# A change to a kernel

A Trainium2 kernel in raw Bass for eight cores. Each change is traced through the code before it is run; then its result is given, and at the end why.

## The inputs

From the reference program:

~~~python
kernel_name = 'mk_seq_postln_d1_jaxref_1024_6555d8'
def setup_inputs(seed: int = 0):
    np.random.seed(seed)
    _w = jnp.asarray
    def _L0_attn_setup():
        import jax, jax.numpy as jnp
        import numpy as np
        B, S, D, H = (2, 2048, 1024, 16)
        HD = D // H
        key = jax.random.key(seed)
        k1, k2, k3 = jax.random.split(key, 3)
        x = jax.random.normal(k1, (B, S, D), dtype=jnp.float32)
        c_attn_kernel = 0.02 * jax.random.normal(k2, (3 * D, D), dtype=jnp.float32)
        c_attn_bias = jnp.zeros((3 * D,), dtype=jnp.float32)
        c_proj_kernel = 0.02 * jax.random.normal(k3, (D, D), dtype=jnp.float32)
        c_proj_bias = jnp.zeros((D,), dtype=jnp.float32)
        return {'hidden_states': x, 'c_attn_kernel': c_attn_kernel, 'c_attn_bias': c_attn_bias, 'c_proj_kernel': c_proj_kernel, 'c_proj_bias': c_proj_bias}
    _L0_attn_in = _L0_attn_setup()
    def _L0_ffn_setup():
        import jax, jax.numpy as jnp
        import numpy as np
        N_EMBD = 1024
        N_STATE = 4096
        key = jax.random.key(seed)
        k_x, k_w1, k_b1, k_w2, k_b2 = jax.random.split(key, 5)
        x = jax.random.normal(k_x, (4, 2048, N_EMBD), dtype=jnp.float32)
        w1 = jax.random.normal(k_w1, (N_EMBD, N_STATE), dtype=jnp.float32) * (1.0 / np.sqrt(N_EMBD))
        b1 = jax.random.normal(k_b1, (N_STATE,), dtype=jnp.float32) * 0.02
        w2 = jax.random.normal(k_w2, (N_STATE, N_EMBD), dtype=jnp.float32) * (1.0 / np.sqrt(N_STATE))
        b2 = jax.random.normal(k_b2, (N_EMBD,), dtype=jnp.float32) * 0.02
        return {'x': x, 'w1': w1, 'b1': b1, 'w2': w2, 'b2': b2}
    _L0_ffn_in = _L0_ffn_setup()
    _d = {
        "L0_attn_hidden_states": _L0_attn_in["hidden_states"],
        "L0_attn_c_attn_kernel": _L0_attn_in["c_attn_kernel"],
        "L0_attn_c_attn_bias": _L0_attn_in["c_attn_bias"],
        "L0_attn_c_proj_kernel": _L0_attn_in["c_proj_kernel"],
        "L0_attn_c_proj_bias": _L0_attn_in["c_proj_bias"],
        "L0_ffn_w1": _L0_ffn_in["w1"],
        "L0_ffn_b1": _L0_ffn_in["b1"],
        "L0_ffn_w2": _L0_ffn_in["w2"],
        "L0_ffn_b2": _L0_ffn_in["b2"],
    }
    _x0 = _d["L0_attn_hidden_states"]
    _d["L0_attn_hidden_states"] = jax.random.normal(jax.random.fold_in(jax.random.key(seed), 1), (8, 4096, 1024), dtype=_x0.dtype)
    del _x0
    return _d
~~~

## The kernel

This version passes the check below.

~~~python
import numpy as np
import ml_dtypes
from collections import deque
import concourse.bass as bass
import concourse.mybir as mybir
from concourse.bass_utils import run_bass_kernel_spmd
F32 = mybir.dt.float32
BF16 = mybir.dt.bfloat16
AF = mybir.ActivationFunctionType
ALU = mybir.AluOpType
AX = mybir.AxisListType
S = 4096
D = 1024
FF = 4096
NPAIR = 8
NG = 8
QB = 512
NKT = 32
TB = 256
NB = S // TB
EPS = 1e-5
class Lane:
    def __init__(self, nc, eng, name):
        self.eng = eng
        self.sem = nc.alloc_semaphore("s_" + name)
        self.count = 0
        self.items = []
        self.fuse = name in ("act", "dve")
    def put(self, emit, *after, mark=True):
        if mark:
            self.count += 1
        self.items.append((emit, after, (self.sem, 1) if mark else None))
        return (self.sem, self.count) if mark else None
    def dma(self, slot, out, in_, *after):
        slot.value += 16
        self.items.append(
            (lambda e=self.eng: e.dma_start(out=out, in_=in_), after, (slot.sem, 16))
        )
        return (slot.sem, slot.value)
    def run(self):
        seen = {}
        for emit, after, inc in self.items:
            waits = {}
            for tok in after:
                if tok is None:
                    continue
                sem, val = tok
                if seen.get(sem, 0) >= val:
                    continue
                waits[sem] = max(waits.get(sem, 0), val)
            for sem, val in waits.items():
                seen[sem] = val
            todo = list(waits.items())
            held = todo.pop() if (todo and self.fuse) else None
            for sem, val in todo:
                self.eng.wait_ge(sem, val)
            done = emit()
            first, last = done if isinstance(done, tuple) else (done, done)
            if held is not None:
                first.wait_op(held[0], held[1], "sem-ge")
            if inc is not None:
                last.then_inc(inc[0], inc[1])
class Slot:
    def __init__(self, nc, name):
        self.sem = nc.alloc_semaphore("d_" + name)
        self.value = 0
def build_nc():
    nc = bass.Bass("TRN2", target_bir_lowering=False)
    def din(name, shape):
        return nc.dram_tensor(name, shape, F32, kind="ExternalInput").ap()
    x_d = din("x", [S, D])
    xb_d = din("xb", [NG, 128, 8 * QB])
    wqk_d = din("wqk", [NPAIR, 128, 2048])
    wv_d = din("wv", [4, 128, 2048])
    wp_d = din("wp", [D, D])
    w1_d = din("w1", [D, FF])
    w2_d = din("w2", [FF, D])
    bqk_d = din("bqk", [128, 16])
    bv_d = din("bv", [1, D])
    bp_d = din("bp", [1, D])
    b1_d = din("b1", [128, 32])
    b2_d = din("b2", [1, D])
    out_d = nc.dram_tensor("out", [S, D], F32, kind="ExternalOutput").ap()
    attn_d = nc.dram_tensor("attn_s", [128, NPAIR, S], BF16, kind="Internal").ap()
    den_d = nc.dram_tensor("den_s", [3, 1024], F32, kind="Internal").ap()
    rec_d = nc.dram_tensor("rec_s", [3, 1024], F32, kind="Internal").ap()
    idb_d = nc.inline_tensor(np.eye(128, dtype=np.float32).astype(ml_dtypes.bfloat16), "idb")
    tri = (np.arange(128)[None, :] >= np.arange(128)[:, None]).astype(np.float32)
    tri_d = nc.inline_tensor(tri.astype(ml_dtypes.bfloat16), "tri")
    def sb(name, cols, dt, parts=128):
        return nc.alloc_sbuf_tensor(name, [parts, cols], dt).ap()
    idb = sb("idb_s", 128, BF16)
    tri_s = sb("tri_s", 128, BF16)
    ones = sb("ones", 128, BF16)
    bqk = sb("bqk_s", 16, F32)
    b1 = sb("b1_s", 32, F32)
    stat = sb("stat", 512, F32)
    cb = sb("cb", 64, F32)
    wide = sb("wide", 64, F32)
    lnst = sb("lnst", 256, F32)
    cexp = sb("cexp", 4, F32)
    bvb = sb("bvb", D, F32)
    wpT = sb("wpT", 8 * 1024, BF16)
    bigA = sb("xT", 8 * S, BF16)
    bigB = sb("qkv", 4 * S + 2 * 32 * 260, BF16)
    bigC = sb("work", 27 * 1024, BF16)
    xT = bigA
    w1 = bigA
    q2 = [bigB[:, S * i : S * i + S] for i in range(2)]
    k2 = [bigB[:, 2 * S + S * i : 2 * S + S * i + S] for i in range(2)]
    va = [bigB[:, 4 * S + 8320 * i : 4 * S + 8320 * i + 8320] for i in range(2)]
    w2 = bigB[:, 0 : 32 * 1024]
    c_at = [0]
    def cut(cols, dt=BF16):
        n = cols * (2 if dt == F32 else 1)
        a = bigC[:, c_at[0] : c_at[0] + n]
        c_at[0] += n
        assert c_at[0] <= 27 * 1024, c_at[0]
        return a.bitcast(F32) if dt == F32 else a
    wqk = [cut(2048) for _ in range(2)]
    wv = [cut(2048) for _ in range(2)]
    pbuf = [cut(1024) for _ in range(5)]
    attU = [cut(1024, F32) for _ in range(3)]
    rb = [cut(1024, F32) for _ in range(2)]
    attC = [cut(512) for _ in range(2)]
    sq = [cut(512) for _ in range(2)]
    c_at[0] = 0
    xbuf = [cut(2048, F32) for _ in range(3)]
    atb = [cut(2048) for _ in range(2)]
    x2T = [cut(2048) for _ in range(2)]
    x2b = cut(2048)
    hbuf = [cut(TB) for _ in range(4)]
    bpb = cut(D, F32)
    b2b = cut(D, F32)
    PS = nc.alloc_psum_tensor("ps", [128, 4096], F32).ap()
    def bank(i):
        return PS[:, 512 * i : 512 * i + 512]
    pe = Lane(nc, nc.tensor, "pe")
    act = Lane(nc, nc.scalar, "act")
    dve = Lane(nc, nc.vector, "dve")
    pool = Lane(nc, nc.gpsimd, "pool")
    sp = Lane(nc, nc.sync, "sp")
    t, v, sc, gp = nc.tensor, nc.vector, nc.scalar, nc.gpsimd
    slots = {}
    def slot(name):
        if name not in slots:
            slots[name] = Slot(nc, name)
        return slots[name]
    ld_x = [None] * NG
    ld_qk = {}
    ld_v = {}
    ld_qk[0] = pool.dma(slot("wqk0"), wqk[0], wqk_d[0])
    ld_x[0] = pool.dma(slot("x0"), xT.rearrange("p (f g c) -> p f g c", f=8, g=NG)[:, :, 0, :],
                       xb_d[0].rearrange("p (f c) -> p f c", f=8))
    ld_v[0] = pool.dma(slot("wv0"), wv[0], wv_d[0])
    for g in range(1, NG):
        ld_x[g] = pool.dma(slot(f"x{g}"), xT.rearrange("p (f g c) -> p f g c", f=8, g=NG)[:, :, g, :],
                           xb_d[g].rearrange("p (f c) -> p f c", f=8))
        if g == 1:
            ld_qk[1] = pool.dma(slot("wqk1"), wqk[1], wqk_d[1])
    ld_v[1] = pool.dma(slot("wv1"), wv[1], wv_d[1])
    ld_wp = pool.dma(slot("wp"), wpT.rearrange("p (k c) -> p k c", k=8),
                     wp_d.rearrange("(k p) c -> p k c", p=128))
    ld_bqk = sp.dma(slot("bqk"), bqk, bqk_d)
    ld_tri = sp.dma(slot("tri"), tri_s, tri_d.ap())
    ld_bv = sp.dma(slot("bv"), bvb, bv_d.broadcast_to([128, D]))
    ld_idb = sp.dma(slot("idb"), idb, idb_d.ap())
    ld_b1 = sp.dma(slot("b1"), b1, b1_d)
    t_ones = dve.put(lambda: v.memset(ones, 1.0))
    t_va = [dve.put(lambda i=i: v.memset(
        va[i].rearrange("p (a c) -> p a c", c=65)[:, :, 64:65], 1.0)) for i in range(2)]
    t_cexp = dve.put(lambda: v.memset(cexp, -0.5))
    gb_free = [None, None]
    gb_next = [0]
    def gbank():
        i = gb_next[0]
        gb_next[0] = 1 - i
        return i
    t_qk = {}
    t_cb = {}
    t_v = {}
    wqk_done = {}
    wv_done = {}
    q2_done = {}
    va_done = {}
    sq_free = [None, None]
    sq_next = [0]
    t_rd = {}
    t_kmn = {}
    def qk_steps(p, qi, g):
        st = {}
        w = wqk[p % 2]
        def step(fc):
            def go():
                if fc == 0:
                    st["b"] = gbank()
                b = st["b"]
                last = fc == 7
                tok = pe.put(
                    lambda: t.matmul(
                        bank(4 + b),
                        w[:, 1024 * qi + 128 * fc : 1024 * qi + 128 * fc + 128],
                        xT[:, S * fc + QB * g : S * fc + QB * g + QB],
                        start=fc == 0, stop=last),
                    *((gb_free[b], ld_qk[p], ld_x[g]) if fc == 0 else ()), mark=last)
                if last:
                    dst = (q2 if qi == 0 else k2)[p % 2][:, QB * g : QB * g + QB]
                    ev = dve.put(
                        lambda: v.tensor_scalar(
                            dst, bank(4 + b), bqk[:, 8 * qi + p : 8 * qi + p + 1], None, ALU.add),
                        tok, ld_bqk, q2_done.get(p - 2))
                    gb_free[b] = ev
                    t_qk[p, qi, g] = ev
                    wqk_done[p] = tok
            return go
        return [(1.0, step(fc)) for fc in range(8)]
    def norm_steps(p, qi, g):
        def square():
            i = sq_next[0]
            sq_next[0] = 1 - i
            src = (q2 if qi == 0 else k2)[p % 2][:, QB * g : QB * g + QB]
            tsq = dve.put(lambda: v.tensor_mul(sq[i], src, src), t_qk[p, qi, g], sq_free[i])
            st["i"], st["t"] = i, tsq
        def summed():
            i, b = st["i"], gbank()
            tok = pe.put(lambda: t.matmul(bank(4 + b), ones, sq[i], start=True, stop=True),
                         st["t"], t_ones, gb_free[b])
            sq_free[i] = tok
            c = 16 * p + 8 * qi + g
            ev = dve.put(lambda: v.reduce_max(stat[:, c : c + 1], bank(4 + b), axis=AX.X), tok)
            gb_free[b] = ev
            t_rd[p, qi, g] = ev
        st = {}
        return square, summed
    def bound(p, g):
        kc = 16 * p + 8 + g
        qc = 16 * p + g
        m = 128 + 8 * p + g
        if g == 0:
            t_kmn[p, g] = dve.put(
                lambda: v.tensor_scalar_mul(stat[:, m : m + 1], stat[:, kc : kc + 1], -0.0625),
                t_rd[p, 1, g])
        else:
            t_kmn[p, g] = dve.put(
                lambda: v.scalar_tensor_tensor(
                    stat[:, m : m + 1], stat[:, kc : kc + 1], -0.0625, stat[:, m - 1 : m],
                    ALU.mult, ALU.min),
                t_rd[p, 1, g], t_kmn[p, g - 1])
        t_cb[p, g] = dve.put(
            lambda: v.scalar_tensor_tensor(
                cb[:, 8 * p + g : 8 * p + g + 1], stat[:, qc : qc + 1], -0.0625,
                stat[:, m : m + 1], ALU.mult, ALU.add),
            t_kmn[p, g], t_rd[p, 0, g])
    def qk_block(p, g):
        sq0, sm0 = norm_steps(p, 0, g)
        sq1, sm1 = norm_steps(p, 1, g)
        def fin():
            sm1()
            bound(p, g)
        out = qk_steps(p, 0, g)
        out.append((0.0, sq0))
        kst = qk_steps(p, 1, g)
        out += kst[:6]
        out.append((1.0, sm0))
        out += kst[6:]
        out.append((0.0, sq1))
        return out, [(1.0, fin)]
    def v_steps(vp, a):
        st = {}
        w = wv[vp % 2]
        def step(h):
            def go():
                if h == 0:
                    st["b"] = gbank()
                b = st["b"]
                tok = None
                for fc in (2 * h, 2 * h + 1):
                    last = fc == 7
                    tok = pe.put(
                        lambda fc=fc, last=last: t.matmul(
                            bank(4 + b)[:, 0:256],
                            xT[:, S * fc + 128 * a : S * fc + 128 * a + 128],
                            w[:, 256 * fc : 256 * fc + 256],
                            start=fc == 0, stop=last),
                        *((gb_free[b], ld_v[vp], ld_x[a // 4]) if fc == 0 else ()), mark=last)
                if h == 3:
                    ev = dve.put(
                        lambda: v.tensor_tensor(
                            va[vp % 2].rearrange("p (a h c) -> p a h c", a=NKT, h=4)[:, a, :, 0:64],
                            bank(4 + b)[:, 0:256].rearrange("p (h c) -> p h c", h=4),
                            bvb[:, 256 * vp : 256 * vp + 256].rearrange("p (h c) -> p h c", h=4),
                            ALU.add),
                        tok, ld_bv, t_va[vp % 2], va_done.get(vp - 2))
                    gb_free[b] = ev
                    t_v[vp, a] = ev
                    wv_done[vp] = tok
            return go
        return [(1.0, step(h)) for h in range(4)]
    def joined(blocks):
        out, tail = [], []
        for work, nxt in blocks:
            out += work[:4] + tail + work[4:]
            tail = nxt
        return out + tail
    def qkv0(g):
        work, tail = qk_block(0, g)
        for a in range(4 * g, 4 * g + 4):
            vs = v_steps(0, a)
            if a == 4 * g:
                vs = vs[:2] + tail + vs[2:]
            work += vs
        return work
    def next_steps(p):
        out = []
        if p + 1 < NPAIR:
            out += joined([qk_block(p + 1, g) for g in range(NG)])
        tiles = {1: (1, 0, 32), 2: (2, 0, 16), 3: (2, 16, 32), 4: (3, 0, 16), 5: (3, 16, 32)}
        if p in tiles:
            vp, lo, hi = tiles[p]
            vs = [s for a in range(lo, hi) for s in v_steps(vp, a)]
            out = vs + out
        return out
    units = [(p, g, j) for p in range(NPAIR) for g in range(NG) for j in range(4 * g + 4)]
    NU = len(units)
    t_st = {}
    t_ex = {}
    t_pv = {}
    uev_tok = [None, None]
    attU_free = [None] * 3
    rb_free = [None] * 2
    attC_free = [None] * 2
    wide_free = [None] * 3
    t_attn = {}
    def first_col(g, j):
        return max(0, 128 * (j - 4 * g))
    def put_scores(i):
        p, g, j = units[i]
        c0 = first_col(g, j)
        u = i % 2
        def go():
            a = b = None
            for h in range(2):
                b = t.matmul(
                    PS[:, 1024 * u + 512 * h + c0 : 1024 * u + 512 * h + 512],
                    k2[p % 2][64 * h : 64 * h + 64, 128 * j : 128 * j + 128],
                    q2[p % 2][64 * h : 64 * h + 64, QB * g + c0 : QB * g + QB],
                    start=True, stop=True)
                a = a or b
            return a, b
        t_st[i] = pe.put(go, t_ex.get(i - 2), t_qk[p, 0, g], t_qk[p, 1, g])
    def put_exp(i):
        p, g, j = units[i]
        c0 = first_col(g, j)
        u = i % 2
        pb = pbuf[i % 5].rearrange("p (h c) -> p h c", h=2)[:, :, c0:]
        ps = PS[:, 1024 * u : 1024 * u + 1024].rearrange("p (h c) -> p h c", h=2)[:, :, c0:]
        tok = act.put(
            lambda: sc.activation(pb, ps, AF.Exp, bias=cb[:, 8 * p + g : 8 * p + g + 1], scale=0.125),
            t_cb[p, g], t_pv.get(i - 5), t_st[i])
        t_ex[i] = tok
        if j < 4 * g:
            return tok
        def mask():
            a = b = None
            for h in range(2):
                q = pbuf[i % 5][:, 512 * h + c0 : 512 * h + c0 + 128]
                b = v.tensor_tensor(q, q, tri_s, ALU.mult)
                a = a or b
            return a, b
        return dve.put(mask, tok, ld_tri)
    t_p = {}
    def put_values(i):
        p, g, j = units[i]
        c0 = first_col(g, j)
        last = j == 4 * g + 3
        for h in range(2):
            hd = 2 * (p % 2) + h
            tok = pe.put(
                lambda h=h, hd=hd: t.matmul(
                    PS[0:65, 3072 + 512 * h + c0 : 3584 + 512 * h],
                    va[(p // 2) % 2][:, 260 * j + 65 * hd : 260 * j + 65 * hd + 65],
                    pbuf[i % 5][:, 512 * h + c0 : 512 * h + 512],
                    start=j == 0, stop=last),
                t_p[i], t_v[p // 2, j], uev_tok[h] if j == 0 else None, mark=h == 1 or last)
            if last:
                n = (NG * p + g) % 3
                uev_tok[h] = dve.put(
                    lambda h=h, n=n: v.tensor_copy(
                        attU[n][0:65, 512 * h : 512 * h + 512],
                        PS[0:65, 3072 + 512 * h : 3584 + 512 * h]),
                    tok, attU_free[n])
        t_pv[i] = tok
        if last:
            q2_done[p] = tok
            va_done[p // 2] = tok
    def tail_a(p, g):
        n = (NG * p + g) % 3
        st = sp.dma(slot(f"da{n}"), den_d[n : n + 1, :], attU[n][64:65, 0:1024], *uev_tok, wide_free[n])
        return sp.dma(slot(f"db{n}"), wide[:, 16 * n : 16 * n + 8],
                      den_d[n : n + 1, :].rearrange("o (q c) -> (o q) c", q=128), st)
    def tail_b(p, g, ldw):
        k = NG * p + g
        n = k % 3
        rc = dve.put(lambda: v.reciprocal(wide[:, 16 * n + 8 : 16 * n + 16], wide[:, 16 * n : 16 * n + 8]),
                     ldw, wide_free[n])
        st = sp.dma(slot(f"dc{n}"), rec_d[n : n + 1, :].rearrange("o (q c) -> (o q) c", q=128),
                    wide[:, 16 * n + 8 : 16 * n + 16], rc)
        wide_free[n] = st
        bc = sp.dma(slot(f"dd{k % 2}"), rb[k % 2][0:64, :], rec_d[n : n + 1, :].broadcast_to([64, 1024]),
                    st, rb_free[k % 2])
        for h in range(2):
            nm = pool.put(
                lambda h=h: gp.tensor_tensor(
                    attC[k % 2][64 * h : 64 * h + 64, :], attU[n][0:64, 512 * h : 512 * h + 512],
                    rb[k % 2][0:64, 512 * h : 512 * h + 512], ALU.mult),
                bc, attC_free[k % 2])
        attU_free[n] = nm
        rb_free[k % 2] = nm
        attC_free[k % 2] = sp.dma(slot(f"at{k % 2}"), attn_d[:, p, QB * g : QB * g + QB], attC[k % 2], nm)
        t_attn[p, g] = attC_free[k % 2]
    for c, go in qkv0(0):
        go()
    fill = deque()
    credit = [0.0]
    rate = [0.0]
    def run_fill(all_=False):
        while fill and (all_ or credit[0] >= fill[0][0]):
            c, go = fill.popleft()
            credit[0] -= c
            go()
        if all_:
            credit[0] = 0.0
    waiting = deque()
    tails = deque()
    loads_done = {}
    put_scores(0)
    for i, (p, g, j) in enumerate(units):
        if j == 0:
            if p == 0:
                run_fill(all_=True)
                if g + 1 < NG:
                    fill.extend(qkv0(g + 1))
                    rate[0] = 34.0 / (4 * g + 3)
                else:
                    fill.extend(next_steps(0))
                    rate[0] = sum(c for c, _ in fill) / 28.0
            elif g == 0:
                run_fill(all_=True)
                if p + 1 < NPAIR and p + 1 not in ld_qk:
                    ld_qk[p + 1] = pool.dma(slot(f"wqk{(p + 1) % 2}"), wqk[(p + 1) % 2], wqk_d[p + 1],
                                            wqk_done[p - 1])
                if p in (2, 4):
                    vp = p // 2 + 1
                    ld_v[vp] = pool.dma(slot(f"wv{vp % 2}"), wv[vp % 2], wv_d[vp], wv_done[vp - 2])
                fill.extend(next_steps(p))
                rate[0] = sum(c for c, _ in fill) / 138.0
        if p == 0 and g == NG - 1 and j == 28:
            run_fill(all_=True)
        if i + 1 < NU:
            if units[i + 1][0] != p:
                run_fill(all_=True)
            elif p == 0 and units[i + 1][1] != g:
                run_fill(all_=True)
            put_scores(i + 1)
        t_p[i] = put_exp(i)
        credit[0] += rate[0]
        run_fill()
        waiting.append(i)
        hold = 3 if units[waiting[0]][2] == 0 and i + 1 < NU else 2
        while waiting and i - waiting[0] >= hold:
            k = waiting.popleft()
            put_values(k)
            kp, kg, kj = units[k]
            if kj == 4 * kg + 3:
                tails.append((i, kp, kg, tail_a(kp, kg)))
            hold = 2
        while tails and i - tails[0][0] >= 9:
            _, kp, kg, ldw = tails.popleft()
            tail_b(kp, kg, ldw)
    while waiting:
        k = waiting.popleft()
        put_values(k)
        kp, kg, kj = units[k]
        if kj == 4 * kg + 3:
            tails.append((0, kp, kg, tail_a(kp, kg)))
    end_pe = t_pv[NU - 1]
    end_uev = uev_tok[1]
    while tails:
        _, kp, kg, ldw = tails.popleft()
        tail_b(kp, kg, ldw)
    end_pool = rb_free[(NPAIR * NG - 1) % 2]
    xT_free = wqk_done[NPAIR - 1]
    ld_w1 = [pool.dma(slot(f"w1_{f}"), w1[:, FF * f : FF * f + FF], w1_d[128 * f : 128 * f + 128, :],
                      xT_free, wv_done[3]) for f in range(8)]
    free_b = [q2_done[6], q2_done[7]]
    ld_w2 = []
    for c in range(16):
        lo = 2048 * c
        need = end_pe if (lo // S) % 2 == 1 or lo >= 4 * S else q2_done[6]
        ld_w2.append(pool.dma(
            slot(f"w2_{c}"), w2[:, lo : lo + 2048].rearrange("p (k c) -> p k c", k=2),
            w2_d[256 * c : 256 * c + 256, :].rearrange("(k p) c -> p k c", p=128), need))
    ld_bp = sp.dma(slot("bp"), bpb, bp_d.broadcast_to([128, D]), end_pool, end_pe, attC_free[0], attC_free[1])
    ld_b2 = sp.dma(slot("b2"), b2b, b2_d.broadcast_to([128, D]))
    t_x = {}
    t_at = {}
    st_out = {}
    t_atfree = {}
    t_xT = {}
    x2T_free = {}
    def load_block(b):
        if b >= NB:
            return
        n = b % 3
        t_x[b] = sp.dma(slot(f"xr{n}"), xbuf[n].rearrange("p (c f) -> p c f", c=2),
                        x_d[TB * b : TB * b + TB, :].rearrange("(c p) f -> p c f", p=128),
                        st_out.get(b - 3), *((end_pool, end_pe) if b < 3 else ()))
        t_at[b] = sp.dma(slot(f"ar{b % 2}"), atb[b % 2].rearrange("p (k c) -> p k c", k=8),
                         attn_d[:, :, TB * b : TB * b + TB],
                         t_attn[NPAIR - 1, b // 2], t_attn[NPAIR - 2, b // 2], t_atfree.get(b - 2))
    load_block(0)
    load_block(1)
    pj_free = [uev_tok[0], uev_tok[1]]
    pj_next = [0]
    t_y = {}
    t_pre = {}
    t_x2 = {}
    t_x2b = {}
    x2b_free = [None, None]
    def add_bias(b):
        n = b % 3
        for c in range(2):
            t_pre[b, c] = pool.put(
                lambda c=c: gp.tensor_tensor(
                    xbuf[n][:, 1024 * c : 1024 * c + 1024], xbuf[n][:, 1024 * c : 1024 * c + 1024],
                    bpb, ALU.add),
                t_x[b], ld_bp)
    def norm_of(b, c, which, after):
        n = b % 3
        o = 64 * which + 32 * c
        y = xbuf[n][:, 1024 * c : 1024 * c + 1024]
        bs = [dve.put(lambda h=h: v.bn_stats(lnst[:, o + 6 * h : o + 6 * h + 6],
                                             y[:, 512 * h : 512 * h + 512]), after[h]) for h in range(2)]
        ag = dve.put(lambda: v.bn_aggr(lnst[:, o + 12 : o + 14], lnst[:, o : o + 12]), *bs)
        ve = dve.put(lambda: v.tensor_scalar_add(lnst[:, o + 14 : o + 15], lnst[:, o + 13 : o + 14], EPS), ag)
        rs = pool.put(lambda: gp.tensor_tensor(lnst[:, o + 16 : o + 17], lnst[:, o + 14 : o + 15],
                                               cexp[:, 0:1], ALU.pow), ve, t_cexp)
        nm = dve.put(lambda: v.scalar_tensor_tensor(
            lnst[:, o + 17 : o + 18], lnst[:, o + 12 : o + 13], -1.0, lnst[:, o + 16 : o + 17],
            ALU.mult, ALU.mult), rs)
        return lnst[:, o + 16 : o + 17], lnst[:, o + 17 : o + 18], nm
    def proj_steps(b):
        n = b % 3
        out = []
        for c in range(2):
            for oh in range(2):
                st = {}
                def step(k, c=c, oh=oh, st=st):
                    def go():
                        if k == 0:
                            st["b"] = pj_next[0]
                            pj_next[0] = 1 - pj_next[0]
                        u = st["b"]
                        tok = pe.put(
                            lambda: t.matmul(
                                bank(6 + u), atb[b % 2][:, 256 * k + 128 * c : 256 * k + 128 * c + 128],
                                wpT[:, 1024 * k + 512 * oh : 1024 * k + 512 * oh + 512],
                                start=k == 0, stop=k == 7),
                            *((pj_free[u], t_at[b], ld_wp) if k == 0 else ()), mark=k == 7)
                        if k == 7:
                            y = xbuf[n][:, 1024 * c + 512 * oh : 1024 * c + 512 * oh + 512]
                            pj_free[u] = t_y[b, c, oh] = dve.put(
                                lambda: v.tensor_tensor(y, bank(6 + u), y, ALU.add), tok, t_pre[b, c])
                            t_atfree[b] = tok
                            if oh == 1:
                                norm1(b, c)
                    return go
                out += [(1.0, step(k)) for k in range(8)]
        return out
    def norm1(b, c):
        n = b % 3
        scl, sft, nm = norm_of(b, c, 0, [t_y[b, c, 0], t_y[b, c, 1]])
        y = xbuf[n][:, 1024 * c : 1024 * c + 1024]
        t_x2b[b, c] = dve.put(
            lambda: v.tensor_scalar(x2b[:, 1024 * c : 1024 * c + 1024], y, scl, sft, ALU.mult, ALU.add),
            nm, x2b_free[c])
        aff = dve.put(lambda: v.tensor_scalar(y, y, scl, sft, ALU.mult, ALU.add), nm, t_x2b[b, c])
        t_x2[b, c] = pool.put(lambda: gp.tensor_tensor(y, y, b2b, ALU.add), aff, ld_b2)
    def turn_steps(b):
        out = []
        for c in range(2):
            def go(c=c):
                u = pj_next[0]
                pj_next[0] = 1 - u
                pb = bank(6 + u).bitcast(BF16)
                def turns():
                    r = a = None
                    for f in range(8):
                        r = t.transpose(pb[:, 128 * f : 128 * f + 128],
                                        x2b[:, 1024 * c + 128 * f : 1024 * c + 128 * f + 128], idb)
                        a = a or r
                    return a, r
                tok = pe.put(turns, t_x2b[b, c], pj_free[u], ld_idb)
                x2b_free[c] = tok
                pj_free[u] = t_xT[b, c] = dve.put(
                    lambda: v.tensor_copy(
                        x2T[b % 2].rearrange("p (f c) -> p f c", f=8)[:, :, 128 * c : 128 * c + 128],
                        pb.rearrange("p (f c) -> p f c", f=8)),
                    tok, x2T_free.get(b - 2))
            out.append((2.0, go))
        return out
    f1_free = [gb_free[0], gb_free[1]]
    t_f1 = {}
    t_h = {}
    h_free = [None] * 4
    f2_free = [None] * 4
    f2_free[0] = f2_free[1] = t_ex[NU - 2]
    f2_free[2] = f2_free[3] = t_ex[NU - 1]
    def put_f1(ui):
        b, hc = divmod(ui, 32)
        def go():
            r = a = None
            for f in range(8):
                r = t.matmul(bank(4 + ui % 2)[:, 0:TB],
                             w1[:, FF * f + 128 * hc : FF * f + 128 * hc + 128],
                             x2T[b % 2][:, TB * f : TB * f + TB], start=f == 0, stop=f == 7)
                a = a or r
            return a, r
        t_f1[ui] = pe.put(go, f1_free[ui % 2], t_xT[b, 0], t_xT[b, 1], *(ld_w1 if ui == 0 else ()))
        x2T_free[b] = t_f1[ui]
        f1_free[ui % 2] = t_h[ui] = act.put(
            lambda: sc.activation(hbuf[ui % 4], bank(4 + ui % 2)[:, 0:TB], AF.Gelu, bias=b1[:, hc : hc + 1]),
            t_f1[ui], h_free[ui % 4], ld_b1)
    def put_f2(ui):
        b, hc = divmod(ui, 32)
        def go():
            r = a = None
            for c in range(2):
                for oh in range(2):
                    r = t.matmul(bank(2 * c + oh), hbuf[ui % 4][:, 128 * c : 128 * c + 128],
                                 w2[:, 1024 * hc + 512 * oh : 1024 * hc + 512 * oh + 512],
                                 start=hc == 0, stop=hc == 31)
                    a = a or r
            return a, r
        tok = pe.put(go, t_h[ui], ld_w2[hc // 2], *(f2_free if hc == 0 else ()))
        h_free[ui % 4] = tok
        return tok
    def finish(b, tok):
        n = b % 3
        sts = []
        for c in range(2):
            ys = []
            for oh in range(2):
                y = xbuf[n][:, 1024 * c + 512 * oh : 1024 * c + 512 * oh + 512]
                f2_free[2 * c + oh] = dve.put(
                    lambda c=c, oh=oh, y=y: v.tensor_tensor(y, bank(2 * c + oh), y, ALU.add),
                    tok, t_x2[b, c])
                ys.append(f2_free[2 * c + oh])
            sts.append(ys)
        fin = []
        for c in range(2):
            scl, sft, nm = norm_of(b, c, 1, sts[c])
            y = xbuf[n][:, 1024 * c : 1024 * c + 1024]
            fin.append(dve.put(
                lambda y=y, scl=scl, sft=sft: v.tensor_scalar(y, y, scl, sft, ALU.mult, ALU.add), nm))
        st_out[b] = sp.dma(slot(f"st{n}"), out_d[TB * b : TB * b + TB, :].rearrange("(c p) f -> p c f", p=128),
                           xbuf[n].rearrange("p (c f) -> p c f", c=2), *fin)
    add_bias(0)
    for c, go in proj_steps(0):
        go()
    load_block(2)
    add_bias(1)
    for c, go in turn_steps(0):
        go()
    pending_end = []
    extra = deque()
    credit = 0.0
    put_f1(0)
    put_f1(1)
    for ui in range(32 * NB):
        b, hc = divmod(ui, 32)
        if hc == 0 and b + 1 < NB:
            extra.extend(proj_steps(b + 1))
        if hc == 20 and b + 1 < NB:
            extra.extend(turn_steps(b + 1))
        if hc == 2 and b + 2 < NB:
            add_bias(b + 2)
        credit += 2.0
        while extra and credit >= extra[0][0]:
            c, go = extra.popleft()
            credit -= c
            go()
        if not extra:
            credit = 0.0
        tok = put_f2(ui)
        if ui + 2 < 32 * NB:
            put_f1(ui + 2)
        if hc == 31:
            finish(b, tok)
            load_block(b + 3)
    for name, s_ in slots.items():
        if name.startswith("st"):
            sp.items.append((lambda: None, ((s_.sem, s_.value),), None))
    with nc.Block() as blk:
        @blk.tensor
        def _(eng):
            pe.run()
        @blk.scalar
        def _(eng):
            act.run()
        @blk.vector
        def _(eng):
            dve.run()
        @blk.gpsimd
        def _(eng):
            pool.run()
        @blk.sync
        def _(eng):
            sp.run()
    return nc
def make_in_maps(inputs, n_cores=8):
    x = np.ascontiguousarray(inputs["L0_attn_hidden_states"])
    wqkv = np.asarray(inputs["L0_attn_c_attn_kernel"])
    bqkv = np.asarray(inputs["L0_attn_c_attn_bias"])
    c = np.ascontiguousarray
    shared = {
        "wqk": c(wqkv[: 2 * D].reshape(2, 8, 128, 8, 128).transpose(1, 4, 0, 3, 2)).reshape(8, 128, 2048),
        "wv": c(wqkv[2 * D :].reshape(4, 256, 8, 128).transpose(0, 3, 2, 1)).reshape(4, 128, 2048),
        "wp": c(np.asarray(inputs["L0_attn_c_proj_kernel"]).T),
        "w1": c(inputs["L0_ffn_w1"]),
        "w2": c(inputs["L0_ffn_w2"]),
        "bqk": c(bqkv[: 2 * D].reshape(16, 128).T),
        "bv": c(bqkv[2 * D :]).reshape(1, D),
        "bp": c(inputs["L0_attn_c_proj_bias"]).reshape(1, D),
        "b1": c(np.asarray(inputs["L0_ffn_b1"]).reshape(32, 128).T),
        "b2": c(inputs["L0_ffn_b2"]).reshape(1, D),
    }
    maps = []
    for i in range(n_cores):
        xb = c(x[i].reshape(NG, QB, 8, 128).transpose(0, 3, 2, 1)).reshape(NG, 128, 8 * QB)
        maps.append(dict(shared, x=c(x[i]), xb=xb))
    return maps
def kernel(**inputs):
    n_cores = 8
    nc = build_nc()
    in_maps = make_in_maps(inputs, n_cores)
    res = run_bass_kernel_spmd(nc, in_maps, core_ids=list(range(n_cores)))
    return np.stack([r["out"] for r in res.results], axis=0)
~~~

## The check

Each version is built for the chip and then run in the instruction-level simulator with its race detector on. The run must end, and the outputs must be finite and agree with the reference within bounds. A version can fail by a data race, a semaphore race, a deadlock, NaN or inf, wrong values, a read of memory that it has not written, or a refusal by the build. The simulator fills memory that was never written with NaN and refuses most reads of bytes that still belong to an earlier tile.

## Change 1, to the kernel above

~~~diff
--- before.py
+++ after.py
@@ -106,9 +106,10 @@
     bigC = sb("work", 27 * 1024, BF16)
     xT = bigA
     w1 = bigA
-    q2 = [bigB[:, S * i : S * i + S] for i in range(2)]
-    k2 = [bigB[:, 2 * S + S * i : 2 * S + S * i + S] for i in range(2)]
-    va = [bigB[:, 4 * S + 8320 * i : 4 * S + 8320 * i + 8320] for i in range(2)]
+    HB = 2 * S + 32 * 260
+    q2 = [bigB[:, HB * i : HB * i + S] for i in range(2)]
+    k2 = [bigB[:, HB * i + S : HB * i + 2 * S] for i in range(2)]
+    va = [bigB[:, HB * i + 2 * S : HB * i + HB] for i in range(2)]
     w2 = bigB[:, 0 : 32 * 1024]
     c_at = [0]
     def cut(cols, dt=BF16):
@@ -125,13 +126,18 @@
     attC = [cut(512) for _ in range(2)]
     sq = [cut(512) for _ in range(2)]
     c_at[0] = 0
-    xbuf = [cut(2048, F32) for _ in range(3)]
-    atb = [cut(2048) for _ in range(2)]
-    x2T = [cut(2048) for _ in range(2)]
+    xbuf = [cut(2048, F32)]
     x2b = cut(2048)
+    x2T = [cut(2048)]
+    xbuf.append(cut(2048, F32))
+    atb = [None, cut(2048)]
+    x2T.append(cut(2048))
+    xbuf.append(cut(2048, F32))
+    b2b = cut(D, F32)
+    c_at[0] = 24 * 1024
     hbuf = [cut(TB) for _ in range(4)]
-    bpb = cut(D, F32)
-    b2b = cut(D, F32)
+    atb[0] = cut(2048)
+    bpb = bvb
     PS = nc.alloc_psum_tensor("ps", [128, 4096], F32).ap()
     def bank(i):
         return PS[:, 512 * i : 512 * i + 512]
@@ -149,12 +155,19 @@
     ld_x = [None] * NG
     ld_qk = {}
     ld_v = {}
-    ld_qk[0] = pool.dma(slot("wqk0"), wqk[0], wqk_d[0])
-    ld_x[0] = pool.dma(slot("x0"), xT.rearrange("p (f g c) -> p f g c", f=8, g=NG)[:, :, 0, :],
-                       xb_d[0].rearrange("p (f c) -> p f c", f=8))
+    xTv = xT.rearrange("p (f g c) -> p f g c", f=8, g=NG)
+    pool.dma(slot("wqk0"), wqk[0][:, 0:1024], wqk_d[0][:, 0:1024])
+    first_x = []
+    for f in range(0, 8, 2):
+        first_x += [pool.dma(slot(f"x0_{f}"), xTv[:, f : f + 2, 0, :],
+                             xb_d[0][:, QB * f : QB * f + 2 * QB].rearrange("p (f c) -> p f c", f=2)), None]
+        if f == 2:
+            ld_qk[0] = pool.dma(slot("wqk0b"), wqk[0][:, 1024:2048], wqk_d[0][:, 1024:2048])
+    ld_q0 = (slots["wqk0"].sem, 16)
+    ld_x[0] = first_x[6]
     ld_v[0] = pool.dma(slot("wv0"), wv[0], wv_d[0])
     for g in range(1, NG):
-        ld_x[g] = pool.dma(slot(f"x{g}"), xT.rearrange("p (f g c) -> p f g c", f=8, g=NG)[:, :, g, :],
+        ld_x[g] = pool.dma(slot(f"x{g}"), xTv[:, :, g, :],
                            xb_d[g].rearrange("p (f c) -> p f c", f=8))
         if g == 1:
             ld_qk[1] = pool.dma(slot("wqk1"), wqk[1], wqk_d[1])
@@ -202,7 +215,9 @@
                         w[:, 1024 * qi + 128 * fc : 1024 * qi + 128 * fc + 128],
                         xT[:, S * fc + QB * g : S * fc + QB * g + QB],
                         start=fc == 0, stop=last),
-                    *((gb_free[b], ld_qk[p], ld_x[g]) if fc == 0 else ()), mark=last)
+                    *((gb_free[b], ld_q0 if (p, qi) == (0, 0) else ld_qk[p], ld_x[g] if g else None)
+                      if fc == 0 else ()),
+                    *((first_x[fc],) if g == 0 else ()), mark=last)
                 if last:
                     dst = (q2 if qi == 0 else k2)[p % 2][:, QB * g : QB * g + QB]
                     ev = dve.put(
@@ -327,6 +342,7 @@
     t_pv = {}
     uev_tok = [None, None]
     attU_free = [None] * 3
+    pool_last = [None]
     rb_free = [None] * 2
     attC_free = [None] * 2
     wide_free = [None] * 3
@@ -413,11 +429,148 @@
                 lambda h=h: gp.tensor_tensor(
                     attC[k % 2][64 * h : 64 * h + 64, :], attU[n][0:64, 512 * h : 512 * h + 512],
                     rb[k % 2][0:64, 512 * h : 512 * h + 512], ALU.mult),
-                bc, attC_free[k % 2])
-        attU_free[n] = nm
+                bc, attC_free[k % 2], pool_last[0])
+        pool_last[0] = attU_free[n] = nm
         rb_free[k % 2] = nm
         attC_free[k % 2] = sp.dma(slot(f"at{k % 2}"), attn_d[:, p, QB * g : QB * g + QB], attC[k % 2], nm)
         t_attn[p, g] = attC_free[k % 2]
+    ld_w1 = []
+    ld_w2 = []
+    def load_w1():
+        for f in range(8):
+            ld_w1.append(pool.dma(
+                slot(f"w1_{f}"), w1[:, FF * f : FF * f + FF], w1_d[128 * f : 128 * f + 128, :],
+                wqk_done[NPAIR - 1], wv_done[3]))
+    def load_w2(lo, hi, *after):
+        for c in range(lo, hi):
+            ld_w2.append(pool.dma(
+                slot(f"w2_{c}"), w2[:, 2048 * c : 2048 * c + 2048].rearrange("p (k c) -> p k c", k=2),
+                w2_d[256 * c : 256 * c + 256, :].rearrange("(k p) c -> p k c", p=128), *after))
+    ld_vec = {}
+    block_mem = [None, (), ()]
+    t_x = {}
+    t_at = {}
+    st_out = {}
+    t_atfree = {}
+    t_xT = {}
+    x2T_free = {}
+    def load_block(b):
+        if b >= NB:
+            return
+        n = b % 3
+        if b == 0:
+            ld_vec["bp"] = sp.dma(slot("bp"), bpb, bp_d.broadcast_to([128, D]), t_v[3, NKT - 1])
+            block_mem[0] = (wqk_done[NPAIR - 1], wqk_done[NPAIR - 2], wv_done[2], wv_done[3])
+        t_x[b] = sp.dma(slot(f"xr{n}"), xbuf[n].rearrange("p (c f) -> p c f", c=2),
+                        x_d[TB * b : TB * b + TB, :].rearrange("(c p) f -> p c f", p=128),
+                        st_out.get(b - 3), *(block_mem[n] if b < 3 else ()))
+        t_at[b] = sp.dma(slot(f"ar{b % 2}"), atb[b % 2].rearrange("p (k c) -> p k c", k=8),
+                         attn_d[:, :, TB * b : TB * b + TB],
+                         t_attn[NPAIR - 1, b // 2], t_attn[NPAIR - 2, b // 2], t_atfree.get(b - 2),
+                         *(block_mem[1] if b == 1 else ()))
+    pj_free = [None, None]
+    pj_next = [0]
+    t_y = {}
+    t_pre = {}
+    t_x2 = {}
+    t_aff = {}
+    t_x2b = {}
+    x2b_free = [None, None]
+    def add_bias(b):
+        n = b % 3
+        for c in range(2):
+            pool_last[0] = t_pre[b, c] = pool.put(
+                lambda c=c: gp.tensor_tensor(
+                    xbuf[n][:, 1024 * c : 1024 * c + 1024], xbuf[n][:, 1024 * c : 1024 * c + 1024],
+                    bpb, ALU.add),
+                t_x[b], ld_vec["bp"], pool_last[0])
+    def norm_of(b, c, which, after):
+        n = b % 3
+        o = 64 * which + 32 * c
+        y = xbuf[n][:, 1024 * c : 1024 * c + 1024]
+        bs = [dve.put(lambda h=h: v.bn_stats(lnst[:, o + 6 * h : o + 6 * h + 6],
+                                             y[:, 512 * h : 512 * h + 512]), after[h]) for h in range(2)]
+        ag = dve.put(lambda: v.bn_aggr(lnst[:, o + 12 : o + 14], lnst[:, o : o + 12]), *bs)
+        ve = dve.put(lambda: v.tensor_scalar_add(lnst[:, o + 14 : o + 15], lnst[:, o + 13 : o + 14], EPS), ag)
+        pool_last[0] = rs = pool.put(lambda: gp.tensor_tensor(lnst[:, o + 16 : o + 17], lnst[:, o + 14 : o + 15],
+                                               cexp[:, 0:1], ALU.pow), ve, t_cexp, pool_last[0])
+        nm = dve.put(lambda: v.scalar_tensor_tensor(
+            lnst[:, o + 17 : o + 18], lnst[:, o + 12 : o + 13], -1.0, lnst[:, o + 16 : o + 17],
+            ALU.mult, ALU.mult), rs)
+        return lnst[:, o + 16 : o + 17], lnst[:, o + 17 : o + 18], nm
+    def proj_steps(b, early=False):
+        n = b % 3
+        out = []
+        for c in range(2):
+            for oh in range(2):
+                st = {}
+                def step(k, c=c, oh=oh, st=st):
+                    def go():
+                        if k == 0:
+                            if early:
+                                st["b"] = gbank()
+                            else:
+                                st["b"] = pj_next[0]
+                                pj_next[0] = 1 - pj_next[0]
+                        u = st["b"]
+                        out_bank, held = (bank(4 + u), gb_free) if early else (bank(6 + u), pj_free)
+                        tok = pe.put(
+                            lambda: t.matmul(
+                                out_bank, atb[b % 2][:, 256 * k + 128 * c : 256 * k + 128 * c + 128],
+                                wpT[:, 1024 * k + 512 * oh : 1024 * k + 512 * oh + 512],
+                                start=k == 0, stop=k == 7),
+                            *((held[u], t_at[b], ld_wp) if k == 0 else ()), mark=k == 7)
+                        if k == 7:
+                            y = xbuf[n][:, 1024 * c + 512 * oh : 1024 * c + 512 * oh + 512]
+                            held[u] = t_y[b, c, oh] = dve.put(
+                                lambda: v.tensor_tensor(y, out_bank, y, ALU.add), tok, t_pre[b, c])
+                            t_atfree[b] = tok
+                            if oh == 1:
+                                norm1(b, c)
+                    return go
+                out += [(1.0, step(k)) for k in range(8)]
+        return out
+    def norm1(b, c):
+        n = b % 3
+        scl, sft, nm = norm_of(b, c, 0, [t_y[b, c, 0], t_y[b, c, 1]])
+        y = xbuf[n][:, 1024 * c : 1024 * c + 1024]
+        t_x2b[b, c] = dve.put(
+            lambda: v.tensor_scalar(x2b[:, 1024 * c : 1024 * c + 1024], y, scl, sft, ALU.mult, ALU.add),
+            nm, x2b_free[c])
+        aff = dve.put(lambda: v.tensor_scalar(y, y, scl, sft, ALU.mult, ALU.add), nm, t_x2b[b, c])
+        t_aff[b, c] = aff
+        if b > 0:
+            add_b2(b, c)
+    def add_b2(b, c):
+        y = xbuf[b % 3][:, 1024 * c : 1024 * c + 1024]
+        pool_last[0] = t_x2[b, c] = pool.put(lambda: gp.tensor_tensor(y, y, b2b, ALU.add), t_aff[b, c], ld_vec["b2"], pool_last[0])
+    def turn_steps(b, early=False):
+        out = []
+        for c in range(2):
+            def go(c=c):
+                if early:
+                    u = gbank()
+                    pb, held = bank(4 + u).bitcast(BF16), gb_free
+                else:
+                    u = pj_next[0]
+                    pj_next[0] = 1 - u
+                    pb, held = bank(6 + u).bitcast(BF16), pj_free
+                def turns():
+                    r = a = None
+                    for f in range(8):
+                        r = t.transpose(pb[:, 128 * f : 128 * f + 128],
+                                        x2b[:, 1024 * c + 128 * f : 1024 * c + 128 * f + 128], idb)
+                        a = a or r
+                    return a, r
+                tok = pe.put(turns, t_x2b[b, c], held[u], ld_idb)
+                x2b_free[c] = tok
+                held[u] = t_xT[b, c] = dve.put(
+                    lambda: v.tensor_copy(
+                        x2T[b % 2].rearrange("p (f c) -> p f c", f=8)[:, :, 128 * c : 128 * c + 128],
+                        pb.rearrange("p (f c) -> p f c", f=8)),
+                    tok, x2T_free.get(b - 2))
+            out.append((2.0, go))
+        return out
     for c, go in qkv0(0):
         go()
     fill = deque()
@@ -428,11 +581,10 @@
             c, go = fill.popleft()
             credit[0] -= c
             go()
-        if all_:
+        if all_ or not fill:
             credit[0] = 0.0
     waiting = deque()
     tails = deque()
-    loads_done = {}
     put_scores(0)
     for i, (p, g, j) in enumerate(units):
         if j == 0:
@@ -454,6 +606,15 @@
                     ld_v[vp] = pool.dma(slot(f"wv{vp % 2}"), wv[vp % 2], wv_d[vp], wv_done[vp - 2])
                 fill.extend(next_steps(p))
                 rate[0] = sum(c for c, _ in fill) / 138.0
+            if p == NPAIR - 1 and g == 0:
+                load_w1()
+            if p == NPAIR - 1 and g == 1:
+                load_w2(0, 8, q2_done[NPAIR - 2])
+            if p == NPAIR - 1 and g == 4:
+                load_block(0)
+                add_bias(0)
+                fill.extend(proj_steps(0, True) + turn_steps(0, True))
+                rate[0] = 0.45
         if p == 0 and g == NG - 1 and j == 28:
             run_fill(all_=True)
         if i + 1 < NU:
@@ -484,131 +645,19 @@
         if kj == 4 * kg + 3:
             tails.append((0, kp, kg, tail_a(kp, kg)))
     end_pe = t_pv[NU - 1]
-    end_uev = uev_tok[1]
     while tails:
         _, kp, kg, ldw = tails.popleft()
         tail_b(kp, kg, ldw)
     end_pool = rb_free[(NPAIR * NG - 1) % 2]
-    xT_free = wqk_done[NPAIR - 1]
-    ld_w1 = [pool.dma(slot(f"w1_{f}"), w1[:, FF * f : FF * f + FF], w1_d[128 * f : 128 * f + 128, :],
-                      xT_free, wv_done[3]) for f in range(8)]
-    free_b = [q2_done[6], q2_done[7]]
-    ld_w2 = []
-    for c in range(16):
-        lo = 2048 * c
-        need = end_pe if (lo // S) % 2 == 1 or lo >= 4 * S else q2_done[6]
-        ld_w2.append(pool.dma(
-            slot(f"w2_{c}"), w2[:, lo : lo + 2048].rearrange("p (k c) -> p k c", k=2),
-            w2_d[256 * c : 256 * c + 256, :].rearrange("(k p) c -> p k c", p=128), need))
-    ld_bp = sp.dma(slot("bp"), bpb, bp_d.broadcast_to([128, D]), end_pool, end_pe, attC_free[0], attC_free[1])
-    ld_b2 = sp.dma(slot("b2"), b2b, b2_d.broadcast_to([128, D]))
-    t_x = {}
-    t_at = {}
-    st_out = {}
-    t_atfree = {}
-    t_xT = {}
-    x2T_free = {}
-    def load_block(b):
-        if b >= NB:
-            return
-        n = b % 3
-        t_x[b] = sp.dma(slot(f"xr{n}"), xbuf[n].rearrange("p (c f) -> p c f", c=2),
-                        x_d[TB * b : TB * b + TB, :].rearrange("(c p) f -> p c f", p=128),
-                        st_out.get(b - 3), *((end_pool, end_pe) if b < 3 else ()))
-        t_at[b] = sp.dma(slot(f"ar{b % 2}"), atb[b % 2].rearrange("p (k c) -> p k c", k=8),
-                         attn_d[:, :, TB * b : TB * b + TB],
-                         t_attn[NPAIR - 1, b // 2], t_attn[NPAIR - 2, b // 2], t_atfree.get(b - 2))
-    load_block(0)
+    load_w2(8, 16, end_pe)
+    block_mem[1] = block_mem[2] = (end_pool, end_pe)
+    ld_vec["b2"] = sp.dma(slot("b2"), b2b, b2_d.broadcast_to([128, D]), end_pool, end_pe)
     load_block(1)
-    pj_free = [uev_tok[0], uev_tok[1]]
-    pj_next = [0]
-    t_y = {}
-    t_pre = {}
-    t_x2 = {}
-    t_x2b = {}
-    x2b_free = [None, None]
-    def add_bias(b):
-        n = b % 3
-        for c in range(2):
-            t_pre[b, c] = pool.put(
-                lambda c=c: gp.tensor_tensor(
-                    xbuf[n][:, 1024 * c : 1024 * c + 1024], xbuf[n][:, 1024 * c : 1024 * c + 1024],
-                    bpb, ALU.add),
-                t_x[b], ld_bp)
-    def norm_of(b, c, which, after):
-        n = b % 3
-        o = 64 * which + 32 * c
-        y = xbuf[n][:, 1024 * c : 1024 * c + 1024]
-        bs = [dve.put(lambda h=h: v.bn_stats(lnst[:, o + 6 * h : o + 6 * h + 6],
-                                             y[:, 512 * h : 512 * h + 512]), after[h]) for h in range(2)]
-        ag = dve.put(lambda: v.bn_aggr(lnst[:, o + 12 : o + 14], lnst[:, o : o + 12]), *bs)
-        ve = dve.put(lambda: v.tensor_scalar_add(lnst[:, o + 14 : o + 15], lnst[:, o + 13 : o + 14], EPS), ag)
-        rs = pool.put(lambda: gp.tensor_tensor(lnst[:, o + 16 : o + 17], lnst[:, o + 14 : o + 15],
-                                               cexp[:, 0:1], ALU.pow), ve, t_cexp)
-        nm = dve.put(lambda: v.scalar_tensor_tensor(
-            lnst[:, o + 17 : o + 18], lnst[:, o + 12 : o + 13], -1.0, lnst[:, o + 16 : o + 17],
-            ALU.mult, ALU.mult), rs)
-        return lnst[:, o + 16 : o + 17], lnst[:, o + 17 : o + 18], nm
-    def proj_steps(b):
-        n = b % 3
-        out = []
-        for c in range(2):
-            for oh in range(2):
-                st = {}
-                def step(k, c=c, oh=oh, st=st):
-                    def go():
-                        if k == 0:
-                            st["b"] = pj_next[0]
-                            pj_next[0] = 1 - pj_next[0]
-                        u = st["b"]
-                        tok = pe.put(
-                            lambda: t.matmul(
-                                bank(6 + u), atb[b % 2][:, 256 * k + 128 * c : 256 * k + 128 * c + 128],
-                                wpT[:, 1024 * k + 512 * oh : 1024 * k + 512 * oh + 512],
-                                start=k == 0, stop=k == 7),
-                            *((pj_free[u], t_at[b], ld_wp) if k == 0 else ()), mark=k == 7)
-                        if k == 7:
-                            y = xbuf[n][:, 1024 * c + 512 * oh : 1024 * c + 512 * oh + 512]
-                            pj_free[u] = t_y[b, c, oh] = dve.put(
-                                lambda: v.tensor_tensor(y, bank(6 + u), y, ALU.add), tok, t_pre[b, c])
-                            t_atfree[b] = tok
-                            if oh == 1:
-                                norm1(b, c)
-                    return go
-                out += [(1.0, step(k)) for k in range(8)]
-        return out
-    def norm1(b, c):
-        n = b % 3
-        scl, sft, nm = norm_of(b, c, 0, [t_y[b, c, 0], t_y[b, c, 1]])
-        y = xbuf[n][:, 1024 * c : 1024 * c + 1024]
-        t_x2b[b, c] = dve.put(
-            lambda: v.tensor_scalar(x2b[:, 1024 * c : 1024 * c + 1024], y, scl, sft, ALU.mult, ALU.add),
-            nm, x2b_free[c])
-        aff = dve.put(lambda: v.tensor_scalar(y, y, scl, sft, ALU.mult, ALU.add), nm, t_x2b[b, c])
-        t_x2[b, c] = pool.put(lambda: gp.tensor_tensor(y, y, b2b, ALU.add), aff, ld_b2)
-    def turn_steps(b):
-        out = []
-        for c in range(2):
-            def go(c=c):
-                u = pj_next[0]
-                pj_next[0] = 1 - u
-                pb = bank(6 + u).bitcast(BF16)
-                def turns():
-                    r = a = None
-                    for f in range(8):
-                        r = t.transpose(pb[:, 128 * f : 128 * f + 128],
-                                        x2b[:, 1024 * c + 128 * f : 1024 * c + 128 * f + 128], idb)
-                        a = a or r
-                    return a, r
-                tok = pe.put(turns, t_x2b[b, c], pj_free[u], ld_idb)
-                x2b_free[c] = tok
-                pj_free[u] = t_xT[b, c] = dve.put(
-                    lambda: v.tensor_copy(
-                        x2T[b % 2].rearrange("p (f c) -> p f c", f=8)[:, :, 128 * c : 128 * c + 128],
-                        pb.rearrange("p (f c) -> p f c", f=8)),
-                    tok, x2T_free.get(b - 2))
-            out.append((2.0, go))
-        return out
+    load_block(2)
+    add_b2(0, 0)
+    add_b2(0, 1)
+    add_bias(1)
+    pj_free[0], pj_free[1] = uev_tok
     f1_free = [gb_free[0], gb_free[1]]
     t_f1 = {}
     t_h = {}
@@ -665,14 +714,6 @@
                 lambda y=y, scl=scl, sft=sft: v.tensor_scalar(y, y, scl, sft, ALU.mult, ALU.add), nm))
         st_out[b] = sp.dma(slot(f"st{n}"), out_d[TB * b : TB * b + TB, :].rearrange("(c p) f -> p c f", p=128),
                            xbuf[n].rearrange("p (c f) -> p c f", c=2), *fin)
-    add_bias(0)
-    for c, go in proj_steps(0):
-        go()
-    load_block(2)
-    add_bias(1)
-    for c, go in turn_steps(0):
-        go()
-    pending_end = []
     extra = deque()
     credit = 0.0
     put_f1(0)
~~~

### Trace

1. The hunks in order:
   - `bigB` is split into two halves of HB columns, each holding q2, k2 and va.
   - The second-phase map of `bigC` is reordered, and `bpb = bvb`.
   - The first x and wqk loads are split over slots `wqk0`, `wqk0b` and `x0_0/2/4/6`.
   - `qk_steps` takes `ld_q0` and `first_x[fc]`.
   - `pool_last` chains the Pool instructions.
   - The block helpers move up and gain `early` forms on banks 4 and 5.
   - `run_fill` clears its credit when `fill` is empty.
   - w1, w2 chunks 0-7 and block 0 start inside pair 7.
   - The tail code shrinks and b2 is added late for block 0.

2. Layout of `bigB`: HB = 8192 + 8320 = 16512, and two halves give 33024 = 4·4096 + 2·8320, so the tensor is filled exactly. Half 0 has q2 at 0:4096, k2 at 4096:8192 and va at 8192:16512. The view with c=65 gives 128 groups. No overlap.

3. Layout of `bigC`, first phase, in bf16 columns: wqk 0:4096, wv 4096:8192, pbuf 8192:13312, attU 13312:19456, rb 19456:23552, attC 23552:24576, sq 24576:25600. Second phase: xbuf0 0:4096, x2b 4096:6144, x2T0 6144:8192, xbuf1 8192:12288, atb1 12288:14336, x2T1 14336:16384, xbuf2 16384:20480, b2b 20480:22528, hbuf 24576:25600, atb0 25600:27648. The last end equals 27·1024, so the assert holds. atb0 lies on columns the first phase never touches.

4. Split loads. `first_x` has eight entries, tokens at 0, 2, 4, 6 and None between. Is fc=1 covered? The DMA at f=0 moves chunks 0 and 1, and PE waited for it at fc=0. For (p, qi) = (0, 0), `ld_q0` is `wqk0` at 16, which covers columns 0:1024; qi=1 waits for `wqk0b`, covering 1024:2048. Could `v_steps`, which waits only for `ld_x[0]` = `x0_6`, read chunks 0-5 too early? `qkv0(0)` puts `qk_block` first, so PE has already waited for all four. Pair 2's load raises `wqk0` to 32 only after `wqk_done[0]`, so the value 16 is unambiguous and both old halves have been read.

5. `load_w1()` at p=7, g=0. It overwrites xT. The pair 7 projections were drained by `run_fill(all_=True)` at the end of pair 6, so `wqk_done[7]` is their final token, and `wv_done[3]` came in pair 5. All xT readers are PE matmuls. The Trainium skill's TensorE page says MATMULs complete in program order, so the waits cover them.

6. `load_w2(0, 8, q2_done[6])` at p=7, g=1. Chunks 0-7 are columns 0:16384, inside half 0. Is `q2_done[6]` the final value? The last unit of pair 6 is index i-5, and at iteration i-1 the lag is 4, above the hold of 3, so its values are queued. Pair 7 scores use half 1, and pairs 6 and 7 use `va[(p // 2) % 2]` = va[1]. va[0] was last read in pair 5. The DVE squares of q2[0] precede the `summed` matmul in PE order, hence precede `q2_done[6]`. Chunk 8 starts at 16384 and touches va[0]'s last 128 columns; it waits for `end_pe`, as do chunks 9-15 over half 1. `ld_w2` has 16 entries in order.

7. `load_block(0)` at p=7, g=4. The bp load overwrites `bvb` after `t_v[3, 31]`, the last DVE reader, and every earlier reader is counted in the same DVE semaphore. xbuf0 waits for `wqk_done[7]`, `wqk_done[6]`, `wv_done[2]` and `wv_done[3]`. Is `t_attn[7, 0]` a real token? g=0 of pair 7 ended 60 units earlier (8+12+16+20=56, plus its own 4), and the tail delay is 9, so it exists. For g=0, k=8p is even, so every pair's store uses slot `at0`, chained by `attC_free`; its wait covers all eight pairs.

8. Early fill: 4·8 steps of cost 1 and two of cost 2 give 36. Units in g=4..7 are 20+24+28+32 = 104, times 0.45 = 46.8. The fill ends near unit 80, before the loop does, so `t_aff[0, c]` and `t_xT[0, c]` exist at `add_b2` and `put_f1`. Clearing credit when empty loses nothing needed here; pairs that still owe work are drained with `all_`.

9. Early banks. Scores use columns 0:2048 (banks 0-3), values use 3072:4096 (banks 6-7), and early projection takes `bank(4 + u)` with `gb_free`. Apart from it, pair 7 puts only the early `turn_steps` transposes there, and they take their bank with `gb_free` too. Each group sits in one bank from k=0 to k=7, and interleaved score matmuls with `start` touch other banks. `held[u]` updates the chosen list, so the next group waits for the DVE read. Later `f1_free` takes the final `gb_free`. `pj_free` is filled from `uev_tok` before the first late step.

10. Do x2b and x2T0 overwrite live wv? Their DVE writes follow `t_y`, which follows `t_pre`, then `t_x[0]`, which waited for both wv tokens. The first Gelu writes hbuf over sq after `t_f1[0]`, and the PE reads of sq precede that matmul. These close.

11. Late buffers. xbuf1 over pbuf 0-3, and atb1 over pbuf 4 and attU0, wait for `(end_pool, end_pe)`; `t_at[1]` receives `block_mem[1]`. xbuf2 and b2b lie over attU and rb and wait for the same pair. The attU row-64 DMA read is earlier in the chain da, db, reciprocal, dc, dd, Pool multiply, so `end_pool` covers it. x2T1's write descends from `t_at[1]`. atb0's reload for block 2 waits for `t_atfree[0]`, set by the early steps.

12. Pool chain. In `tail_b` both halves wait for the previous `pool_last`, and the h=1 token is a count reached only when h=0 has also incremented. The halves write disjoint attC partitions. The skill's GPSIMD page warns that consecutive Pool instructions are no barrier between cores; the new waits only add order. `add_b2(0, c)` waits for `t_aff`, `ld_vec["b2"]` and `pool_last`, and `finish(0)` waits for `t_x2[0, c]`.

13. Can the queues lock? Every wait names a token already emitted, on every lane, including `nm` on DVE waiting for Pool `rs`. Emission order is therefore a valid execution order. The closures in `proj_steps` bind `out_bank`, `held` and `u` inside each `go`, and `k` in each `step(k)`, so late emission uses the right bank. Semaphores total about 74 of the 256 on the core, of which some are reserved.

14. New operands keep their former forms: Pool touches only SBUF, and the PSUM reads are DVE's. The riskiest new access is the w2 load into half 0 while pair 7 runs; `q2_done[6]` together with the new halves closes it. No fault is found, so a pass is forecast.

Verdict before the run: it passes the check (chance of passing: 91 in 100).

### Result

The version passed the check. It also gave the right result on a Trainium2 chip.

## Why change 1 passed

A near version failed with a data race:

~~~text
RaceCondition: Serialization hazard (Pool instruction with Q7 core 4 writing SBUF partitions 64-79 then Pool instruction with Q7 core 0 writing SBUF partitions 64-79): the earlier instruction is Pool instruction #165 and engine Pool is only synchronized with Pool instructions through #163 when the current instruction issues; two Q7 cores both reading, or both writing, the same 16 SBUF partitions at the same time can corrupt data and hang the Pool engine (seen on trn2 hardware). Make the Pool engine wait for the earlier instruction's completion before it issues the current one.
Earlier instruction:
[cut]
~~~

From that version to this one (the hunks that bear on the fault; 2 others are left out):

~~~diff
--- before.py
+++ after.py
@@ -343,4 +343,5 @@
     uev_tok = [None, None]
     attU_free = [None] * 3
+    pool_last = [None]
     rb_free = [None] * 2
     attC_free = [None] * 2
@@ -429,6 +430,6 @@
                     attC[k % 2][64 * h : 64 * h + 64, :], attU[n][0:64, 512 * h : 512 * h + 512],
                     rb[k % 2][0:64, 512 * h : 512 * h + 512], ALU.mult),
-                bc, attC_free[k % 2])
-        attU_free[n] = nm
+                bc, attC_free[k % 2], pool_last[0])
+        pool_last[0] = attU_free[n] = nm
         rb_free[k % 2] = nm
         attC_free[k % 2] = sp.dma(slot(f"at{k % 2}"), attn_d[:, p, QB * g : QB * g + QB], attC[k % 2], nm)
@@ -479,9 +480,9 @@
         n = b % 3
         for c in range(2):
-            t_pre[b, c] = pool.put(
+            pool_last[0] = t_pre[b, c] = pool.put(
                 lambda c=c: gp.tensor_tensor(
                     xbuf[n][:, 1024 * c : 1024 * c + 1024], xbuf[n][:, 1024 * c : 1024 * c + 1024],
                     bpb, ALU.add),
-                t_x[b], ld_vec["bp"])
+                t_x[b], ld_vec["bp"], pool_last[0])
     def norm_of(b, c, which, after):
         n = b % 3
@@ -492,6 +493,6 @@
         ag = dve.put(lambda: v.bn_aggr(lnst[:, o + 12 : o + 14], lnst[:, o : o + 12]), *bs)
         ve = dve.put(lambda: v.tensor_scalar_add(lnst[:, o + 14 : o + 15], lnst[:, o + 13 : o + 14], EPS), ag)
-        rs = pool.put(lambda: gp.tensor_tensor(lnst[:, o + 16 : o + 17], lnst[:, o + 14 : o + 15],
-                                               cexp[:, 0:1], ALU.pow), ve, t_cexp)
+        pool_last[0] = rs = pool.put(lambda: gp.tensor_tensor(lnst[:, o + 16 : o + 17], lnst[:, o + 14 : o + 15],
+                                               cexp[:, 0:1], ALU.pow), ve, t_cexp, pool_last[0])
         nm = dve.put(lambda: v.scalar_tensor_tensor(
             lnst[:, o + 17 : o + 18], lnst[:, o + 12 : o + 13], -1.0, lnst[:, o + 16 : o + 17],
@@ -543,5 +544,5 @@
     def add_b2(b, c):
         y = xbuf[b % 3][:, 1024 * c : 1024 * c + 1024]
-        t_x2[b, c] = pool.put(lambda: gp.tensor_tensor(y, y, b2b, ALU.add), t_aff[b, c], ld_vec["b2"])
+        pool_last[0] = t_x2[b, c] = pool.put(lambda: gp.tensor_tensor(y, y, b2b, ALU.add), t_aff[b, c], ld_vec["b2"], pool_last[0])
     def turn_steps(b, early=False):
         out = []
~~~

The fragile place is the Pool queue in pair 7. The change calls `add_bias(0)` and the `norm_of` power step while `tail_b` multiplies are still being issued. `add_bias` works on 128 partitions starting at 0, so Q7 core 4 writes partitions 64-79. The `h=1` multiply writes `attC[k % 2][64 * h : 64 * h + 64, :]`, an operand starting at 64, so core 0 writes partitions 64-79. The buffers differ, so no data token links the two instructions.

The near version's message names exactly this pattern: core 4, then core 0, on partitions 64-79, with Pool synchronized only through #163 while #165 is the earlier instruction. The likely pair is an `add_bias` or power instruction followed by an `h=1` multiply. The message states the deciding rule: Pool must wait for the earlier instruction's completion. The GPSIMD page adds that consecutive Pool instructions are no barrier between cores.

The differing lines thread `pool_last[0]` through `tail_b`, `add_bias`, `norm_of` and `add_b2`. The two multiplies of one tail need no wait between them, because each partition group stays with the same core. In the earlier passing kernel all multiplies came first, and `t_x[0]` waited for `end_pool`, so `add_bias(0)` followed their completion.

The trace in hindsight. The forecast was right. Step 12 touched the decisive lines but not the danger: it says "the new waits only add order" and never asks which core serves partitions 64-79 in each instruction, so the need for `pool_last` went unseen. Step 14 accordingly named the w2 load as the riskiest access.

Step 7 is false in "ended 60 units earlier (8+12+16+20=56, plus its own 4)". Groups 1 to 3 hold 8+12+16=36 units, so g=0 ended 36 units before g=4, and 40 units of pair 7 precede it. The token still exists with a tail delay of 9.

The other recounts hold. The result supports the w2 and block 0 reuse waits in the simulator, and the chip run gave the right result.

To carry over. When Pool work on full 128-partition operands is moved among Pool instructions whose operands start at partition 64, map each operand's partitions to Q7 cores from its own start and check for a completion wait wherever the core changes, even between unrelated buffers.
